# A change to a kernel

A Trainium2 kernel in raw Bass for eight cores. Each change is traced through the code before it is run; then its result is given, and at the end why.

## The inputs

From the reference program:

~~~python
kernel_name = 'mk_seq_preln_d1_jaxref_1024_a85a97'
def setup_inputs(seed: int = 0):
    np.random.seed(seed)
    _w = jnp.asarray
    def _L0_attn_setup():
        import jax, jax.numpy as jnp
        import numpy as np
        DIM = 1024
        NUM_HEADS = 16
        HEAD_DIM = DIM // NUM_HEADS
        SCALE = HEAD_DIM ** (-0.5)
        key = jax.random.key(seed)
        k1, k2, k3 = jax.random.split(key, 3)
        x = jax.random.normal(k1, (4, 2048, DIM), dtype=jnp.float32)
        w_qkv = jax.random.normal(k2, (DIM, 3 * DIM), dtype=jnp.float32) * DIM ** (-0.5)
        b_qkv = jnp.zeros((3 * DIM,), dtype=jnp.float32)
        w_proj = jax.random.normal(k3, (DIM, DIM), dtype=jnp.float32) * DIM ** (-0.5)
        b_proj = jnp.zeros((DIM,), dtype=jnp.float32)
        return {'x': x, 'w_qkv': w_qkv, 'b_qkv': b_qkv, 'w_proj': w_proj, 'b_proj': b_proj}
    _L0_attn_in = _L0_attn_setup()
    def _L0_ffn_setup():
        import jax, jax.numpy as jnp
        import numpy as np
        MANT_BITS = 8
        _PWL_X = jnp.linspace(-4.0, 4.0, 33, dtype=jnp.float32)
        _PWL_Y = 0.5 * _PWL_X * (1.0 + jax.lax.erf(_PWL_X / jnp.sqrt(jnp.float32(2.0))))
        def float2fix(x, mantissa_bits):
            s = jnp.float32(2.0 ** mantissa_bits)
            q = jnp.round(x * s) / s
            return x + jax.lax.stop_gradient(q - x)
        def pwlin_gelu_basic(x, mantissa_bits_in, mantissa_bits_out):
            xq = float2fix(x, mantissa_bits_in)
            y = jnp.interp(xq, _PWL_X, _PWL_Y)
            y = jnp.where(xq > 4.0, xq, jnp.where(xq < -4.0, jnp.float32(0.0), y))
            return float2fix(y, mantissa_bits_out)
        key = jax.random.key(seed)
        k_x, k_w1, k_b1, k_w2, k_b2 = jax.random.split(key, 5)
        dim, ff_dim = (1024, 4096)
        B, S = (32, 512)
        sc1 = 1.0 / np.sqrt(dim)
        sc2 = 1.0 / np.sqrt(ff_dim)
        return {'x': jax.random.normal(k_x, (B, S, dim), dtype=jnp.float32), 'w1': jax.random.uniform(k_w1, (dim, ff_dim), jnp.float32, -sc1, sc1), 'b1': jax.random.uniform(k_b1, (ff_dim,), jnp.float32, -sc1, sc1), 'w2': jax.random.uniform(k_w2, (ff_dim, dim), jnp.float32, -sc2, sc2), 'b2': jax.random.uniform(k_b2, (dim,), jnp.float32, -sc2, sc2)}
    _L0_ffn_in = _L0_ffn_setup()
    _d = {
        "L0_attn_x": _L0_attn_in["x"],
        "L0_attn_w_qkv": _L0_attn_in["w_qkv"],
        "L0_attn_b_qkv": _L0_attn_in["b_qkv"],
        "L0_attn_w_proj": _L0_attn_in["w_proj"],
        "L0_attn_b_proj": _L0_attn_in["b_proj"],
        "L0_ffn_w1": _L0_ffn_in["w1"],
        "L0_ffn_b1": _L0_ffn_in["b1"],
        "L0_ffn_w2": _L0_ffn_in["w2"],
        "L0_ffn_b2": _L0_ffn_in["b2"],
    }
    _x0 = _d["L0_attn_x"]
    _d["L0_attn_x"] = jax.random.normal(jax.random.fold_in(jax.random.key(seed), 1), (16, 2048, 1024), dtype=_x0.dtype)
    del _x0
    return _d
~~~

## The kernel

This version passes the check below. Parts that the changes do not touch are left out, as marked.

~~~python
import contextlib
import numpy as np
import concourse.bass as bass
import concourse.mybir as mybir
from concourse.bass_utils import run_bass_kernel_spmd
F32 = mybir.dt.float32
BF16 = mybir.dt.bfloat16
I32 = mybir.dt.int32
I16 = mybir.dt.int16
AF = mybir.ActivationFunctionType
ALU = mybir.AluOpType
AX = mybir.AxisListType
NSEQ = 2
S = 2048
D = 1024
FF = 4096
NDC = 8
NTT = 16
NPAIR = 8
NG = NSEQ * NPAIR
QB = 256
NQB = S // QB
NKT = S // 128
TB = 512
NB = NSEQ * S // TB
NHM = FF // 128
NHP = NHM // 2
# ... lines 28 to 33 stand in the diff
GUARD = 60.0
class Slots:
    def __init__(self, slots):
        self.free = [(k, None) for k in slots]
    def take(self):
        return self.free.pop(0)
    def give(self, k, user):
        self.free.append((k, user))
class Lane:
    def __init__(self, lo, hi, tasks):
        self.lo, self.hi = lo, hi
        self.tasks = [gen for gen, _ in tasks]
        self.units = sum(n for _, n in tasks)
        self.done = 0
    def step(self, t):
        if t < self.lo:
            return
        if t + 1 >= self.hi:
            yield from self.pump(1 << 30)
        else:
            yield from self.pump(-(-self.units * (t + 1 - self.lo) // (self.hi - self.lo)) - self.done)
    def pump(self, n):
        while n > 0 and self.tasks:
            try:
                got = next(self.tasks[0])
                n -= 1
                self.done += 1
                yield from got
            except StopIteration as e:
                if e.value:
                    yield from e.value
                self.tasks.pop(0)
class Plan:
    def __init__(self):
        self.index = {}
        self.count = {}
        self.bank = {}
        self.bank_prev = {}
        self.slot = {}
# ... lines 73 to 85 stand in the diff
        self.count[kind] = self.count.get(kind, 0) + 1
# ... lines 87 to 93 stand in the diff
        self.later.setdefault(self.clock + dt, []).extend(items)
    def tick(self):
        out = self.later.pop(self.clock, [])
        self.clock += 1
        done = []
        for item in out:
# ... lines 100 to 106 stand in the diff
            return [item] + [("w1load", i) for i in range(5)]
        return [item]
    def load_x(self, unit, ring):
# ... lines 110 to 113 left out
    def transposes(self, unit):
        self.open_bank(unit, self.fbank)
        self.close_bank(unit, self.fbank)
        return unit
    def qk_tile(self, g, which, tb):
        unit = ("qk", g, which, tb)
        self.open_bank(unit, self.fbank)
        for dc in range(NDC - 1):
            yield [("qkm", unit, dc)]
        self.close_bank(unit, self.fbank)
        yield [("qkm", unit, NDC - 1), unit]
    def qk_task(self, g):
        for which in (1, 0):
            for tb in range(4):
                for items in self.qk_tile(g, which, tb):
# ... lines 129 to 137 stand in the diff
    def v_task(self, s, nb, tts):
        for tt in tts:
            unit = ("v", s, nb, tt)
            self.open_bank(unit, self.fbank)
            for dc in range(NDC - 1):
                yield [("vm", unit, dc)]
            self.close_bank(unit, self.fbank)
            items = [("vm", unit, NDC - 1), unit]
# ... lines 146 to 152 left out
        for tt in range(8):
# ... lines 154 to 177 left out
        for item in (("gn", 0, 1), ("gn", 0, 0), ("gd", 0)):
# ... lines 179 to 182 left out
    def ln1_task(self):
        late = None
        for gi in range(4):
            tts = range(4 * gi, 4 * gi + 4)
            yield [self.load_x(("xb", tt), self.xring) for tt in tts]
            for tt in tts:
                yield [("stat1", tt)]
            yield [("rstd1", gi)]
            for tt in tts:
# ... lines 192 to 201 stand in the diff
        for tt in range(3):
            yield [("pl", s, tt)]
        for tt in range(n):
            yield self.proj_load(s, tt, self.xring)
    def proj_rows(self, s, tt):
        items = [self.transposes(("trp", s, tt))]
        return items + [("pl", s, tt + 3)] if tt + 3 < NTT else items
    def proj_task(self, s, ahead, banks):
        yield self.proj_rows(s, 0)
        for tt in range(NTT):
            if tt + 1 < NTT:
                yield self.proj_rows(s, tt + 1)
            for nb in range(2):
                unit = ("proj", s, tt, nb)
                self.open_bank(unit, banks)
                for dc in range(NDC - 1):
                    yield [("projm", unit, dc)]
                self.close_bank(unit, banks)
                items = [("projm", unit, NDC - 1), unit]
                if nb == 1:
                    items.append(("x1", s, tt))
                    self.number(f"xs{self.slot[('xp', s, tt)]}", ("x1", s, tt))
                    self.xring.give(self.slot[("xp", s, tt)], ("x1", s, tt))
                    if tt + ahead < NTT:
                        items += self.proj_load(s, tt + ahead, self.xring)
                yield items
    def ln2_task(self, b, ring):
        s, tb = divmod(b, 4)
        first = [("rstd2", b)]
        late = None
        for i in range(5):
            if i < 4:
# ... lines 234 to 293 stand in the diff
        for items in self.proj_ahead(1, 2):
            yield from items
    def w1_unit(self, k):
        b, hp = divmod(k, NHP)
        for h in range(2):
            for dc in range(NDC - 1):
                yield [("w1m", k, h, dc)]
            yield [("w1m", k, h, NDC - 1), ("w1", k, h)]
    def w2_half(self, b, h):
        j, half = divmod(h, 2)
        tt, nb = divmod(j, 2)
        unit = ("w2", b, tt, nb)
        first = []
# ... lines 307 to 310 left out
        for i in range(15):
            yield first + [("w2m", unit, 16 * half + i)]
            first = []
        items = [("w2m", unit, 16 * half + 15)]
# ... lines 315 to 323 left out
        self.lanes = []
# ... lines 325 to 328 left out
    def ffn_step(self, k):
        b, hp = divmod(k, NHP)
        hh = k - NHP - 1
        pre, fill, post = [], [], []
# ... lines 333 to 346 left out
        for lane in self.lanes:
            pre += lane.step(k)
        n = 0
        while gens:
            left = []
            for gen in gens:
                items = next(gen, None)
# ... lines 354 to 371 left out
    def wait_ge(self, sem, v):
        if v > self.passed.get(sem.name, 0):
            self.passed[sem.name] = v
            self.e.wait_ge(sem, v)
# ... lines 376 to 383 left out
def build():
    nc = bass.Bass("TRN2", target_bir_lowering=False, dynamic_dma_scratch_size=16384)
    plan = Plan()
# ... lines 387 to 404 left out
    es = contextlib.ExitStack()
    with es:
        def sb(name, shape, dt, st=None):
            return (st or es).enter_context(nc.sbuf_tensor(name, shape, dt))
        sem = {name: es.enter_context(nc.semaphore(name)) for name in SEMS}
        identb = sb("identb", [128, 128], BF16)
        ones32 = sb("ones32", [128, 32], BF16)
        onesq = sb("onesq", [128, 128], BF16)
        bqt = sb("bqt", [128, 16], F32)
        b1t = sb("b1t", [128, 32], F32)
        c025 = sb("c025", [128, 1], F32)
        gb = sb("gb", [128, NG], F32)
        gm = sb("gm", [128, 4], F32)
        gmb = sb("gmb", [128, 2], BF16)
# ... lines 419 to 424 left out
        xntm = sb("xntm", [128, 2, 1024], BF16)
        ceps = sb("ceps", [128, 1], F32)
        esX = contextlib.ExitStack()
# ... lines 428 to 436 stand in the diff
        wv = sb("wv", [128, NDC, 512], BF16, esA)
        vt0 = sb("vt0", [128, NTT, 8 * 65], BF16, esA)
        bvbc = sb("bvbc", [128, 1024], F32, esA)
        sq = sb("sq", [128, 4, 512], BF16, esA)
        stg = sb("stg", [128, 2, NDC, 128], BF16, esA)
# ... lines 442 to 451 stand in the diff
        wpj = sb("wpj", [128, NDC, D], BF16, esA)
        xmore = sb("xmore", [128, 1024], F32, esA)
        vt = [vt0, vt1]
        esA.close()
        esB = contextlib.ExitStack()
        w1s = sb("w1s", [128, 5, NDC, 128], BF16, esB)
        w2b = sb("w2b", [128, NHM, D], BF16, esB)
        n16 = sb("n16", [128, 3, 1024], I16, esB)
        nf = sb("nf", [128, 2, 1024], I16, esB)
        g0 = sb("g0", [128, 2, 1024], F32, esB)
        g1 = sb("g1", [128, 2, 1024], F32, esB)
        gbuf0 = sb("gbuf0", [128, NHM, TB], BF16, esB)
        gbuf1 = sb("gbuf1", [128, NHM, TB], BF16, esB)
        t32 = sb("t32", [128, 2, 512], I32, esB)
        b2bc = sb("b2bc", [128, 1024], F32, esB)
        gbuf = [gbuf0, gbuf1]
        esB.close()
        xslot = [xin[:, i, :] for i in range(3)] + [xmore[:]] + [xext[:, i, :] for i in range(4)]
        NROW = {"xa": 0, "xb": 16}
        def evacuated(unit):
            kind = unit[0]
            if kind == "tr0":
                return sem["tr0_a"], ix[unit] + 1
            if kind == "qk" and unit[1] == 0:
                return sem["qk_a"], ix[unit] + 1
            if kind == "qk":
                return sem["qk_v"], ix[unit] + 1 - 8
            return sem[{"tr1": "tr1_v", "tr2": "tr2_v", "trp": "trp_v", "v": "v_v", "gn": "gm_v", "gd": "gg_v", "proj": "proj_v",
                        "w2": "t32_v"}[kind]], ix[unit] + 1
# ... lines 481 to 498 left out
        N_EXP = NG * PAIR
        PV0_END = 12 * PAIR
        def tensor(engine):
            e = Once(engine)
            def bank_free(unit):
# ... lines 504 to 510 stand in the diff
                for c in range(NDC):
                    ins = engine.transpose(pt[:, c * 128:(c + 1) * 128], src[:, c * 128:(c + 1) * 128], identb[:])
                ins.then_inc(signal, 1)
            def qk_matmul(unit, dc):
                _, g, which, tb = unit
                s = g // NPAIR
                if dc == 0:
                    e.wait_ge(sem[f"wqk{g % 2}"], 32 * (g // 2 + 1))
                    if s == 0:
                        e.wait_ge(sem["tr0_a"], 4 * tb + 4)
# ... lines 521 to 527 stand in the diff
            def v_matmul(unit, dc):
                _, s, nb, tt = unit
                if dc == 0:
                    e.wait_ge(sem["wv"], 16 * (2 * s + nb + 1))
                    if s == 0:
                        e.wait_ge(sem["tr0_a"], tt + 1)
# ... lines 534 to 554 stand in the diff
            def guard_norms(unit):
                _, g, which = unit
                bank_free(unit)
# ... lines 558 to 571 stand in the diff
                if kind == "tr0":
                    row_transposes(a, xntm[:, plan.row[a], :], (sem["ap0_a"], a[1] + 1), sem["tr0_mm"])
                elif kind == "tr1":
                    row_transposes(a, xntm[:, plan.row[a], :], (sem["ap1_v"], a[1] + 1), sem["tr1_mm"])
                elif kind == "tr2":
                    b, i = a[1:]
                    if b < 2:
                        row_transposes(a, xntm[:, plan.row[a], :], (sem["ap2_v"], 4 * b + i + 1), sem["tr2_mm"])
                    else:
                        row_transposes(a, xntm[:, plan.row[a], :], (sem["ap2_a"], 4 * b - 8 + i + 1), sem["tr2_mm"])
                elif kind == "trp":
                    n = 16 * a[1] + a[2]
                    row_transposes(a, arow[:, n % 3, :], (sem[f"pl{n % 3}"], 16 * (n // 3 + 1)), sem["trp_mm"])
# ... lines 585 to 595 left out
                    w1_matmul(*a[1:])
                elif kind == "w2m":
                    w2_matmul(a[1], a[2])
# ... lines 599 to 615 stand in the diff
            def product(n):
                g, m = divmod(n, PAIR)
                t, j = divmod(n, NKS)
# ... lines 619 to 634 stand in the diff
                ins.then_inc(sem["pv_mm"], 1)
            def w1_matmul(k, h, dc):
                b, hp = divmod(k, NHP)
                i = 2 * k + h
                if dc == 0:
                    e.wait_ge(sem[f"w1in{i % 5}"], 16 * (i // 5 + 1))
                    e.wait_ge(sem["tr2_v"], 4 * b + 4)
                    if k < 2:
# ... lines 643 to 649 stand in the diff
            def w2_matmul(unit, hm):
                _, b, tt, nb = unit
                if hm == 0:
# ... lines 653 to 674 stand in the diff
        def vector(engine):
            e = Once(engine)
            chain = [0]
            stat_n = [0]
            def linked(ins):
                ins.then_inc(sem["chain_v"], 1)
# ... lines 681 to 709 left out
            def stats0(gi):
                sl = slice(4 * gi, 4 * gi + 4)
# ... lines 712 to 719 left out
            def apply(unit, row, unit_x, ready, done):
                j = plan.row[unit]
                k = plan.slot[unit_x]
                e.wait_ge(*ready)
                row_free(e, row)
# ... lines 725 to 731 stand in the diff
                _, g, which, tb = unit
                dst = (qp, kp)[which][:, g % 3, tb * 512:(tb + 1) * 512]
                n = ix[unit]
                e.wait_ge(*evacuated(unit))
                if n >= 8:
                    _, gg, ww, _ = plan_qk[n - 8 if n < 12 else n - 4]
                    e.wait_ge(sem["gn_mm"], ix[("gn", gg, ww)] + 1)
                engine.tensor_tensor(squares(n), dst, dst, ALU.mult).then_inc(sem["sq_v"], 1)
            def item(a):
# ... lines 741 to 746 left out
                elif kind == "rstd1":
                    sl = slice(16 + 4 * a[1], 20 + 4 * a[1])
                    e.wait_ge(sem["st1_v"], 4 * a[1] + 4)
                    rstd(lnst[:, sl, :], lnr[:, sl, :], 1.0, sem["rs1_v"])
# ... lines 751 to 756 left out
                elif kind == "qk":
                    _, g, which, tb = a
                    p = g % NPAIR
                    if g > 0:
                        e.wait_ge(sem["qk_mm"], ix[a] + 1)
                        e.wait_ge(sem["consts"], 32)
# ... lines 763 to 775 stand in the diff
                    e.wait_ge(sem["ones_v"], 2)
                    if s == 1:
                        e.wait_ge(sem["pv_mm"], (4 + 4 * nb) * PAIR)
# ... lines 779 to 792 stand in the diff
                elif kind == "b1":
                    e.wait_ge(sem["later"], 48)
                    engine.tensor_scalar(b1t[:], b1t[:], 256.0, None, ALU.mult).then_inc(sem["b1_v"], 1)
                elif kind == "b2":
                    e.wait_ge(sem["b2in"], 16)
                    engine.tensor_scalar(b2bc[:], b2bc[:], 256.0, None, ALU.mult).then_inc(sem["b2_v"], 1)
                elif kind == "trp":
# ... lines 800 to 802 left out
                    row_copy(a, pl[:, n % 4, :, :], sem["trp_mm"], sem["trp_v"])
                elif kind == "proj":
# ... lines 805 to 814 stand in the diff
                    engine.tensor_tensor(xslot[k][:, cols], xslot[k][:, cols], bpbc[:, cols], ALU.add
                                         ).then_inc(sem["x1_v"], 1)
                elif kind == "x1":
                    _, s, tt = a
                    e.wait_ge(sem["x1_v"], 2 * (16 * s + tt) + 2)
                    row_stats(plan.slot[("xp", s, tt)], st2[:, 16 * s + tt, :], sem["st2_v"])
                elif kind == "rstd2":
                    sl = slice(4 * a[1], 4 * a[1] + 4)
                    e.wait_ge(sem["st2_v"], 4 * a[1] + 4)
                    rstd(st2[:, sl, :], lnr[:, sl, :], 256.0, sem["rs2_v"])
# ... lines 825 to 827 left out
                elif kind == "tr2":
                    _, b, i = a
                    if b >= 2:
                        e.wait_ge(sem["w1_mm"], NHM * (b - 1))
# ... lines 832 to 834 left out
                    row_copy(a, xn2[:, b % 2, :, i * 128:(i + 1) * 128], sem["tr2_mm"], sem["tr2_v"])
                elif kind == "w1" and a[2] == 1:
                    parts(a[1])
                elif kind == "act":
                    interpolate(a[1])
# ... lines 840 to 846 stand in the diff
                if t >= 4:
                    e.wait_ge(sem[f"att_st{t % 4}"], 16 * (t // 4))
                engine.tensor_tensor(att[:, t % 4, :, :], o[:, :, 0:64],
                                     rc[:, t % 2, :].rearrange("q (j c) -> q j c", c=1).to_broadcast([128, 4, 64]),
                                     ALU.mult).then_inc(sem["att_v"], 1)
            def parts(k):
# ... lines 853 to 859 left out
                engine.tensor_scalar(nf[:, k % 2, :], n16[:, nb3, :], -64, None, ALU.bitwise_and).then_inc(sem["nf_v"], 1)
# ... lines 861 to 863 left out
            def interpolate(k):
# ... lines 865 to 876 left out
                e.wait_ge(sem["exp_a"], N_EXP)
# ... lines 878 to 886 left out
            def add_out(a):
                _, b, tt, nb = a
                j = ix[a]
                k = plan.slot[("xr", b, tt)]
# ... lines 891 to 897 stand in the diff
                engine.scalar_tensor_tensor(xslot[k][:, cols], t32[:, j % 2, :], 1.0 / 256.0, xslot[k][:, cols],
                                            ALU.mult, ALU.add).then_inc(sem["res_v"], 1)
            engine.memset(onesq[:], 1.0 / 32.0)
            engine.memset(c025[:], 0.25)
            engine.memset(ceps[:], EPS)
            engine.memset(ones32[:], 1.0).then_inc(sem["const_v"], 1)
            for v_ in vt:
                engine.memset(v_[:].rearrange("q t (h j) -> q t h j", j=65)[:, :, :, 64:65], 1.0
# ... lines 906 to 917 stand in the diff
            for pre, fill, post in plan.ffn:
                for a in pre + fill + post:
                    item(a)
        def scalar(engine):
            e = Once(engine)
            def item(a):
                kind = a[0]
                if kind == "stats0":
                    sl = slice(4 * a[1], 4 * a[1] + 4)
                    e.wait_ge(sem["const_v"], 1)
                    e.wait_ge(sem["st0_v"], 4 * a[1] + 4)
                    engine.activation(lnr[:, sl, 1], lnst[:, sl, 1], AF.Sqrt, bias=ceps[:, 0:1]
                                      ).then_inc(sem["sqrt_a"], 1)
                elif kind == "ap0":
                    apply(a, ("xa", a[1]), (sem["rs0_v"], a[1] // 4 + 1), sem["ap0_a"])
                elif kind == "ap2" and a[1] >= 2:
# ... lines 934 to 940 stand in the diff
                elif kind == "qk" and a[1] == 0:
# ... lines 942 to 948 stand in the diff
                    if a[2] == 0 and a[1] > 0:
                        gelus(a[1] - 1)
                elif kind == "gelu":
                    gelus(a[1])
            def apply(unit, unit_x, ready, done):
                j = plan.row[unit]
                k = plan.slot[unit_x]
                e.wait_ge(*ready)
                e.wait_ge(*x_in(unit_x))
                row_free(e, unit)
                r = lnr[:, LN_AT(unit), :]
                engine.activation(xntm[:, j, :], xslot[k], AF.Identity, bias=r[:, 1:2], scale=r[:, 0:1]).then_inc(done, 1)
# ... lines 961 to 967 stand in the diff
                e.wait_ge(sem["w1_mm"], 2 * k + h + 1)
# ... lines 969 to 975 stand in the diff
                if k >= 2:
                    e.wait_ge(sem["act_v"], k - 1)
                engine.activation(g0[:, k % 2, :], nf[:, k % 2, :], AF.Gelu, bias=0.0, scale=1.0 / 256.0)
                engine.activation(g1[:, k % 2, :], nf[:, k % 2, :], AF.Gelu, bias=c025[:, 0:1], scale=1.0 / 256.0
# ... lines 980 to 989 stand in the diff
                for a in pre + fill + post:
                    item(a)
        def gpsimd(engine):
            e = Once(engine)
            def item(a):
# ... lines 995 to 1002 left out
                elif kind == "load_wv":
                    s, nb = a[1:]
                    e.wait_ge(sem["v_mm"], ix[("v", *((s, 0) if nb else (s - 1, 1)), NTT - 1)] + 1)
                    wv_in(nb)
                elif kind == "load_later":
                    engine.dma_start(out=bpbc[:], in_=bproj.partition_broadcast(128)).then_inc(sem["later"], 16)
                    engine.dma_start(out=b1t[:], in_=b1.rearrange("(c q) -> q c", q=128),
                                     allow_slow_non_contiguous=True).then_inc(sem["later"], 16)
                    engine.dma_start(out=wpj[:], in_=wproj.rearrange("(c q) n -> q c n", q=128)
                                     ).then_inc(sem["later"], 16)
                elif kind == "cast_w1":
                    hm = a[1]
# ... lines 1015 to 1017 left out
                elif kind == "load_xn":
                    tb = a[1]
                    e.wait_ge(sem["stg0"], 16 * (2 * tb + 2))
                    e.wait_ge(sem["stg1"], 16 * (2 * tb + 2))
                    e.wait_ge(sem["qk_mm"], ix[("qk", NPAIR - 1, 0, tb)] + 1)
                    e.wait_ge(sem["v_mm"], 2 * NTT)
                    engine.dma_start(out=xn[:, :, tb * 512:(tb + 1) * 512], in_=xnd[tb]).then_inc(sem[f"xn{tb}"], 16)
# ... lines 1025 to 1028 left out
            def wqk_in(g):
                p, k = g % NPAIR, g % 2
                for i in range(2):
                    engine.dma_start(out=wqk[:, k, i, :, :],
                                     in_=wqkv[:, i * D + p * 128:i * D + (p + 1) * 128].rearrange(
                                         "(c q) n -> q c n", q=128)).then_inc(sem[f"wqk{k}"], 16)
            def wv_in(nb):
                engine.dma_start(out=wv[:], in_=wqkv[:, 2 * D + nb * 512:2 * D + (nb + 1) * 512].rearrange(
                    "(c q) n -> q c n", q=128)).then_inc(sem["wv"], 16)
# ... lines 1038 to 1051 left out
        def sync(engine):
            e = Once(engine)
            def load_row(unit, src):
# ... lines 1055 to 1069 left out
                engine.dma_start(out=xslot[k], in_=src).then_inc(sem[f"xl{k}"], 16)
# ... lines 1071 to 1078 left out
            def item(a):
# ... lines 1080 to 1086 left out
                elif kind in ("xc", "xr"):
                    s, tb = divmod(a[1], 4)
                    row = tb * TB + a[2] * 128
# ... lines 1090 to 1096 left out
                elif kind == "pl":
                    _, s, tt = a
# ... lines 1099 to 1106 left out
                elif kind == "x1":
                    _, s, tt = a
# ... lines 1109 to 1116 left out
                    e.wait_ge(sem["att_v"], NG * NQB)
# ... lines 1118 to 1122 left out
                    e.wait_ge(sem["att_v"], t + 1)
# ... lines 1124 to 1127 left out
                elif kind == "w2" and a[3] == 1:
                    _, b, tt, nb = a
# ... lines 1130 to 1154 left out
        rows = [u for u in ROWS(plan)]
# ... lines 1156 to 1196 left out
    for pre, fill in plan.att:
# ... lines 1198 to 1200 left out
    for pre, fill, post in plan.ffn:
# ... lines 1202 to 1226 left out
~~~

## The check

Each version is built for the chip and then run in the instruction-level simulator with its race detector on. The run must end, and the outputs must be finite and agree with the reference within bounds. A version can fail by a data race, a semaphore race, a deadlock, NaN or inf, wrong values, a read of memory that it has not written, or a refusal by the build. The simulator fills memory that was never written with NaN and refuses most reads of bytes that still belong to an earlier tile. The race detector takes semaphore waits and drains, with what follows from them, as order. Queue order serves between TensorE's matmuls and transposes, except in the row-tile case below; on another engine it does not order a compute instruction's write after an earlier compute instruction's read, whatever the distance. It also counts as data races, when nothing orders them, two engines on one PSUM bank and 32-partition quadrant, reads included; two matmuls from different row tiles of one tiling mode into one bank and quadrant; and two Pool instructions in which different Q7 cores both read or both write the same 16 partitions, the cores being counted from each operand's start partition. A wait on an engine's compute instruction covers its earlier compute instructions. Most reads of SBUF or PSUM bytes last written under another tensor's name are refused, padding included.

## Change 1, to the kernel above

~~~diff
--- before.py
+++ after.py
@@ -28,6 +28,11 @@
 NKS = NKT // 2
 PAIR = NQB * NKS
 NST = NB * NHP
+NDS = NG * PAIR // 2
+GDS = PAIR // 2
+QUOTA = 4
+B_PV = 6
+B_FILL = 7
 SCALE = 64.0 ** -0.5
 EPS = 1e-5
 RSQ_MAGIC = 1597463007.0
@@ -73,13 +78,19 @@
         self.slot_prev = {}
         self.row = {}
         self.later = {}
+        self.small = []
         self.clock = 0
-        self.fbank = Slots(range(2))
-        self.obank = Slots(range(2))
+        self.open_unit = None
+        self.closed = False
+        self.fbank = Slots([4, 5, B_FILL])
         self.xring = Slots(range(8))
         self.pro = list(self.prologue())
-        self.att = [self.att_step(n) for n in self.att_steps()]
+        self.pro_users = [u for k, u in self.fbank.free if k != B_FILL]
+        self.fbank.free = [(k, u) for k, u in self.fbank.free if k == B_FILL]
+        self.att = [self.att_step(d) for d in self.att_steps()]
         self.after_att = list(self.between())
+        self.fbank.free.append((5, None))
+        self.obank = Slots([B_PV, 4])
         self.ffn = [self.ffn_step(k) for k in self.ffn_steps()]
     def number(self, kind, key):
         self.index[(kind, *key)] = self.count.get(kind, 0)
@@ -87,7 +98,10 @@
     def open_bank(self, unit, ring):
         k, prev = ring.take()
         self.bank[unit], self.bank_prev[unit] = k, prev
+        self.open_unit = unit
     def close_bank(self, unit, ring):
+        self.open_unit = None
+        self.closed = True
         self.number(unit[0], unit[1:])
         ring.give(self.bank[unit], unit)
     def at(self, dt, *items):
@@ -100,7 +114,7 @@
             done.extend(self.now(item))
         return done
     def now(self, item):
-        if item[0] in ("gn", "gd"):
+        if item[0] in ("gn", "gd", "tr1", "tr2"):
             self.open_bank(item, self.fbank)
             self.close_bank(item, self.fbank)
         elif item[0] == "w1first":
@@ -129,9 +143,9 @@
                     if items[-1][0] == "qk" and which == 0 and g == NPAIR - 1:
                         items = items + [("load_xn", tb)]
                     if len(items) > 1 and tb == 3:
-                        self.at(2, ("gn", g, which))
+                        self.at(1, ("gn", g, which))
                         if which == 0:
-                            self.at(10, ("gd", g))
+                            self.at(3, ("gd", g))
                             if g + 2 < NG:
                                 items = items + [("load_wqk", g + 2)]
                     yield items
@@ -192,10 +206,11 @@
                 yield [("ap1", tt)]
                 self.xring.give(self.slot[("xb", tt)], ("ap1", tt))
                 if late is not None:
-                    yield [self.transposes(("tr1", late))]
+                    self.small.append(("tr1", late))
+                    yield []
                 late = tt
+        self.small.append(("tr1", late))
         yield []
-        yield [self.transposes(("tr1", late))]
     def proj_load(self, s, tt, ring):
         return [self.load_x(("xp", s, tt), ring)]
     def proj_ahead(self, s, n):
@@ -234,60 +249,85 @@
                 first.append(self.load_x(("xc", b, i), ring))
                 yield first
                 first = []
-            if late is not None:
+            if late is not None and b < 2:
+                self.small.append(("tr2", b, late))
+                yield []
+            elif late is not None:
                 yield [self.transposes(("tr2", b, late))]
             if i < 4:
                 yield [("ap2", b, i)]
                 ring.give(self.slot[("xc", b, i)], ("ap2", b, i))
                 late = i
-    def pause(self, n):
-        for _ in range(n):
-            yield []
     def ffn_start(self):
-        self.at(16, ("w1first",))
+        self.at(8, ("w1first",))
         yield []
     def att_steps(self):
         qk, v = self.qk_task, self.v_task
-        self.lanes = [
-            Lane(0, 6 * PAIR - 1, [(qk(1), 64), (v(0, 1, range(0, 4)), 32), (qk(2), 64), (v(0, 1, range(4, 8)), 32),
-                                   (qk(3), 64), (v(0, 1, range(8, 12)), 32), (qk(4), 64),
-                                   (v(0, 1, range(12, 16)), 32), (qk(5), 64), (qk(6), 64), (qk(7), 64)]),
-            Lane(PAIR // 2, 6 * PAIR - 64, [(self.ln1_task(), 58)]),
-            Lane(6 * PAIR + 6, 8 * PAIR - 16, [(v(1, 0, range(16)), 128), (qk(8), 64)]),
-        ]
+        self.first = [(GDS * max(g - 2, 0), qk(g)) for g in (1, 2, 3, 4)] + [
+            (4 * GDS - 8, qk(5)), (4 * GDS, qk(6)), (5 * GDS, qk(7)), (6 * GDS - 6, v(1, 0, range(16))),
+            (6 * GDS, qk(8)), (7 * GDS, qk(9)), (8 * GDS + 1, v(1, 1, range(16)))]
+        self.first += [(GDS * (g - 2), qk(g)) for g in range(10, 16)] + [(0, self.ffn_start())]
+        self.second = [(0, v(0, 1, range(16))), (8 * GDS + 3, self.proj_task(0, 2, self.fbank))]
+        self.rows = [(2, 2, self.ln1_task()), (NDS - 64, 2, self.ln2_task(0, self.xring)),
+                     (NDS - 64, 2, self.ln2_task(1, self.xring))]
         self.over = False
         self.w2n = 0
-        for n in range(NG * PAIR):
-            if n == 6 * PAIR:
+        for d in range(NDS):
+            if d == 6 * GDS:
                 self.xext_users = [u for k, u in self.xring.free if k >= 4]
                 self.xring.free = [(k, u) for k, u in self.xring.free if k < 4]
-            if n == 8 * PAIR:
-                self.lanes.append(Lane(n, NG * PAIR - 8, [
-                    (qk(9), 64), (v(1, 1, range(0, 4)), 32), (qk(10), 64), (v(1, 1, range(4, 8)), 32),
-                    (qk(11), 64), (v(1, 1, range(8, 12)), 32), (qk(12), 64), (v(1, 1, range(12, 16)), 32),
-                    (qk(13), 64), (qk(14), 64), (self.proj_ahead(0, 2), 5), (self.pause(24), 24), (qk(15), 64),
-                    (self.ffn_start(), 1), (self.proj_task(0, 2, self.fbank), 272)]))
-            if n == 14 * PAIR + 16:
-                self.lanes.append(Lane(n, NG * PAIR - 4, [(self.ln2_task(0, self.xring), 12),
-                                                          (self.ln2_task(1, self.xring), 12)]))
-            yield n
-    def att_step(self, n):
-        g, m = divmod(n, PAIR)
+            yield d
+        assert not self.first and not self.second and not self.rows and not self.small and self.open_unit is None
+    def fill_step(self, d):
+        self.closed = False
+        if self.open_unit is None and self.small:
+            return self.now(self.small.pop(0))
+        out = []
+        if self.open_unit is None:
+            ready = [row for row in (self.first, self.second) if row and row[0][0] <= d]
+            if not ready:
+                return out
+            self.source = ready[0]
+        n = 0
+        while n < QUOTA and not self.closed:
+            try:
+                got = next(self.source[0][1])
+            except StopIteration:
+                self.source.pop(0)
+                if not self.source or self.source[0][0] > d:
+                    return out
+                continue
+            n += 1
+            out += got
+        return out
+    def att_step(self, d):
+        g, m = divmod(d, GDS)
         pre, fill = [], []
         if m == 0 and 1 <= g <= 11:
             pre += [("cast_w1", hm) for hm in range(3 * g - 3, min(3 * g, NHM))]
-        if n == PAIR:
+        if d == GDS:
             pre.append(("b1",))
-        if self.over and n % 6 == 0 and self.w2n < NHM:
+        if self.over and d % 3 == 0 and self.w2n < NHM:
             pre.append(("w2load", self.w2n))
             self.w2n += 1
-        for item in self.tick():
-            self.over = self.over or item[0] == "w1first"
-            pre.append(item)
-        for lane in self.lanes:
-            fill += lane.step(n)
-        if n > 1 and n % NKS == 1:
-            self.later.setdefault(self.clock + 1, []).append(("tail", n // NKS - 1))
+        if d == 8 * GDS:
+            for items in self.proj_ahead(0, 2):
+                pre += items
+        for item in self.later.pop(self.clock, []):
+            if item[0] in ("gn", "gd"):
+                self.small.append(item)
+            else:
+                self.over = self.over or item[0] == "w1first"
+                pre += self.now(item)
+        self.clock += 1
+        fill += self.fill_step(d)
+        if self.rows and d >= self.rows[0][0] and d % self.rows[0][1] == 0 and not any(u[0][:2] == "tr" for u in self.small):
+            try:
+                fill += next(self.rows[0][2])
+            except StopIteration:
+                self.rows.pop(0)
+        if d % 4 == 1 and d >= 5:
+            self.later.setdefault(self.clock, []).append(("tail", (d - 5) // 4))
         return pre, fill
     def between(self):
         yield ("tail", NG * NQB - 1)
@@ -428,9 +468,7 @@
         xext = sb("xext", [128, 4, 1024], F32, esX)
         esX.close()
         xn2 = sb("xn2", [128, 2, NDC, TB], BF16)
-        pS = es.enter_context(nc.psum_tensor("pS", [128, 2, 1024], F32))
-        pO = es.enter_context(nc.psum_tensor("pO", [128, 2, 512], F32))
-        pF = es.enter_context(nc.psum_tensor("pF", [128, 2, 512], F32))
+        ps = es.enter_context(nc.psum_tensor("ps", [128, 8, 512], F32))
         esA = contextlib.ExitStack()
         xn = sb("xn", [128, NDC, S], BF16, esA)
         wqk = sb("wqk", [128, 2, 2, NDC, 128], BF16, esA)
@@ -442,10 +480,9 @@
         vt1 = sb("vt1", [128, NTT, 8 * 65], BF16, esA)
         qp = sb("qp", [128, 3, S], BF16, esA)
         kp = sb("kp", [128, 3, S], BF16, esA)
-        PT = sb("PT", [128, 4, 1024], BF16, esA)
+        PT = sb("PT", [128, 6, 1024], BF16, esA)
         att = sb("att", [128, 4, 4, 64], BF16, esA)
         rc = sb("rc", [128, 2, 4], F32, esA)
-        sb("gap", [128, 704], F32, esA)
         arow = sb("arow", [128, 3, 1024], BF16, esA)
         bpbc = sb("bpbc", [128, 1024], F32, esA)
         pl = sb("pl", [128, 4, NPAIR, 128], BF16, esA)
@@ -504,7 +541,7 @@
                 if plan.bank_prev[unit] is not None:
                     e.wait_ge(*evacuated(plan.bank_prev[unit]))
             def row_transposes(unit, src, ready, signal):
-                pt = pF[:, plan.bank[unit], :].bitcast(BF16)
+                pt = ps[:, plan.bank[unit], :].bitcast(BF16)
                 e.wait_ge(sem["ident"], 16)
                 e.wait_ge(*ready)
                 bank_free(unit)
@@ -521,7 +558,7 @@
                     else:
                         e.wait_ge(sem[f"xn{tb}"], 16)
                     bank_free(unit)
-                ins = engine.matmul(pF[:, plan.bank[unit], :], wqk[:, g % 2, which, dc, :],
+                ins = engine.matmul(ps[:, plan.bank[unit], :], wqk[:, g % 2, which, dc, :],
                                     xn[:, dc, tb * 512:(tb + 1) * 512], start=(dc == 0), stop=(dc == NDC - 1))
                 if dc == NDC - 1:
                     ins.then_inc(sem["qk_mm"], 1)
@@ -534,21 +571,20 @@
                     else:
                         e.wait_ge(sem[f"xn{tt // 4}"], 16)
                     bank_free(unit)
-                ins = engine.matmul(pF[:, plan.bank[unit], :], xn[:, dc, tt * 128:(tt + 1) * 128], wv[:, dc, :],
+                ins = engine.matmul(ps[:, plan.bank[unit], :], xn[:, dc, tt * 128:(tt + 1) * 128], wv[:, dc, :],
                                     start=(dc == 0), stop=(dc == NDC - 1))
                 if dc == NDC - 1:
                     ins.then_inc(sem["v_mm"], 1)
             def proj_matmul(unit, dc):
                 _, s, tt, nb = unit
                 i = (16 * s + tt) % 4
-                bank = pF if s == 0 else pO
                 if dc == 0:
                     e.wait_ge(sem["later"], 48)
                     e.wait_ge(sem["trp_v"], 16 * s + tt + 1)
                     bank_free(unit)
                     if s == 1 and tt == 0:
                         e.wait_ge(sem["att_v"], NG * NQB)
-                ins = engine.matmul(bank[:, plan.bank[unit], :], pl[:, i, dc, :], wpj[:, dc, nb * 512:(nb + 1) * 512],
+                ins = engine.matmul(ps[:, plan.bank[unit], :], pl[:, i, dc, :], wpj[:, dc, nb * 512:(nb + 1) * 512],
                                     start=(dc == 0), stop=(dc == NDC - 1))
                 if dc == NDC - 1:
                     ins.then_inc(sem["proj_mm"], 1)
@@ -558,14 +594,14 @@
                 e.wait_ge(sem["const_v"], 1)
                 for j in range(4):
                     e.wait_ge(sem["sq_v"], ix[("qk", g, which, j)] + 1)
-                    ins = engine.matmul(pF[32 * j:32 * j + 32, plan.bank[unit], :], ones32[:],
+                    ins = engine.matmul(ps[32 * j:32 * j + 32, plan.bank[unit], :], ones32[:],
                                         squares(ix[("qk", g, which, j)]), start=True, stop=True,
                                         tile_position=(0, 32 * j))
                 ins.then_inc(sem["gn_mm"], 1)
             def guard_sum(unit):
                 bank_free(unit)
                 e.wait_ge(sem["gmb_v"], ix[unit] + 1)
-                engine.matmul(pF[:, plan.bank[unit], 0:1], onesq[:], gmb[:, 0:1], start=True, stop=True
+                engine.matmul(ps[:, plan.bank[unit], 0:1], onesq[:], gmb[:, 0:1], start=True, stop=True
                               ).then_inc(sem["gd_mm"], 1)
             def item(a):
                 kind = a[0]
@@ -599,17 +635,20 @@
             def scores(n):
                 g, m = divmod(n, PAIR)
                 qb, j = divmod(m, NKS)
-                r, sl = g % 3, n % 2
+                r, sl = g % 3, n % 3
                 cols = slice(qb * QB, (qb + 1) * QB)
                 e.wait_ge(*qk_out(g, 0, qb // 2))
                 e.wait_ge(*qk_out(g, 1, j // 2))
-                if n >= 2:
-                    e.wait_ge(sem["exp_a"], n - 1)
+                if n >= 3:
+                    e.wait_ge(sem["exp_a"], n - 2)
+                if n == 2:
+                    for u in plan.pro_users:
+                        e.wait_ge(*evacuated(u))
                 for i in range(2):
                     kt = 2 * j + i
                     for h in range(2):
                         rows = slice(64 * h, 64 * h + 64)
-                        ins = engine.matmul(pS[:, sl, h * 512 + i * QB:h * 512 + (i + 1) * QB],
+                        ins = engine.matmul(ps[:, 2 * sl + h, i * QB:(i + 1) * QB],
                                             kp[rows, r, kt * 128:(kt + 1) * 128], qp[rows, r, cols],
                                             start=True, stop=True, skip_group_check=True)
                 ins.then_inc(sem["sc_mm"], 1)
@@ -619,16 +658,16 @@
                 s, p = divmod(g, NPAIR)
                 nb, head = divmod(2 * p, 8)
                 e.wait_ge(sem["exp_a"], n + 1)
-                if j == 0 and t >= 2:
-                    e.wait_ge(sem["att_v"], t - 1)
+                if j == 0 and t >= 1:
+                    e.wait_ge(sem["att_v"], t)
                 for i in range(2):
                     kt = 2 * j + i
                     e.wait_ge(*evacuated(("v", s, nb, kt)))
                     for h in range(2):
                         for qt in range(2):
                             at = h * 512 + i * QB + qt * 128
-                            ins = engine.matmul(pO[:, t % 2, (qt * 2 + h) * 65:(qt * 2 + h + 1) * 65],
-                                                PT[:, n % 4, at:at + 128],
+                            ins = engine.matmul(ps[:, B_PV, (qt * 2 + h) * 65:(qt * 2 + h + 1) * 65],
+                                                PT[:, n % 6, at:at + 128],
                                                 vt[nb][:, kt, (head + h) * 65:(head + h + 1) * 65],
                                                 start=(kt == 0 and h == 0 and qt == 0), stop=(kt == NKT - 1),
                                                 skip_group_check=True)
@@ -643,7 +682,7 @@
                         e.wait_ge(sem["exp_a"], N_EXP)
                     else:
                         e.wait_ge(sem["n16_a"], 2 * (k - 2) + 2)
-                ins = engine.matmul(pS[:, k % 2, h * 512:(h + 1) * 512], w1s[:, i % 5, dc, :], xn2[:, b % 2, dc, :],
+                ins = engine.matmul(ps[:, 2 * (k % 2) + h, :], w1s[:, i % 5, dc, :], xn2[:, b % 2, dc, :],
                                     start=(dc == 0), stop=(dc == NDC - 1))
                 if dc == NDC - 1:
                     ins.then_inc(sem["w1_mm"], 1)
@@ -653,22 +692,24 @@
                     bank_free(unit)
                     e.wait_ge(sem["w2in"], 16 * NHM)
                 e.wait_ge(sem["act_v"], b * NHP + hm // 2 + 1)
-                ins = engine.matmul(pO[:, plan.bank[unit], :], gbuf[b % 2][:, hm, tt * 128:(tt + 1) * 128],
+                ins = engine.matmul(ps[:, plan.bank[unit], :], gbuf[b % 2][:, hm, tt * 128:(tt + 1) * 128],
                                     w2b[:, hm, nb * 512:(nb + 1) * 512], start=(hm == 0), stop=(hm == NHM - 1))
                 if hm == NHM - 1:
                     ins.then_inc(sem["w2_mm"], 1)
             for a in plan.pro:
                 item(a)
-            for n, (pre, fill) in enumerate(plan.att):
+            for d, (pre, fill) in enumerate(plan.att):
                 for a in pre:
                     item(a)
-                scores(n)
-                if n >= 2:
-                    product(n - 2)
+                scores(2 * d)
+                scores(2 * d + 1)
+                if d >= 2:
+                    product(2 * d - 4)
+                    product(2 * d - 3)
                 for a in fill:
                     item(a)
-            product(NG * PAIR - 2)
-            product(NG * PAIR - 1)
+            for n in range(NG * PAIR - 4, NG * PAIR):
+                product(n)
             for pre, fill, post in plan.ffn:
                 for a in pre + fill + post:
                     item(a)
@@ -725,7 +766,7 @@
                 r = lnr[:, LN_AT(unit), :]
                 engine.tensor_scalar(xntm[:, j, :], xslot[k], r[:, 0:1], r[:, 1:2], ALU.mult, ALU.add).then_inc(done, 1)
             def row_copy(unit, dst, mm, done):
-                pt = pF[:, plan.bank[unit], :].bitcast(BF16)
+                pt = ps[:, plan.bank[unit], :].bitcast(BF16)
                 e.wait_ge(mm, ix[unit] + 1)
                 engine.tensor_copy(dst, pt.rearrange("q (c w) -> q c w", w=128)).then_inc(done, 1)
             def square(unit):
@@ -763,13 +804,13 @@
                         if g >= 3:
                             e.wait_ge(sem["sc_mm"], (g - 2) * PAIR)
                         engine.tensor_scalar((qp, kp)[which][:, g % 3, tb * 512:(tb + 1) * 512],
-                                             pF[:, plan.bank[a], :], bqt[:, which * 8 + p:which * 8 + p + 1], None,
+                                             ps[:, plan.bank[a], :], bqt[:, which * 8 + p:which * 8 + p + 1], None,
                                              ALU.add).then_inc(sem["qk_v"], 1)
                     square(a)
                 elif kind == "v":
                     _, s, nb, tt = a
                     dst = vt[nb][:, tt, :].rearrange("q (h j) -> q h j", j=65)[:, :, 0:64]
-                    src = pF[:, plan.bank[a], :].rearrange("q (h j) -> q h j", j=64)
+                    src = ps[:, plan.bank[a], :].rearrange("q (h j) -> q h j", j=64)
                     add = bvbc[:, nb * 512:(nb + 1) * 512].rearrange("q (h j) -> q h j", j=64)
                     e.wait_ge(sem["v_mm"], ix[a] + 1)
                     e.wait_ge(sem["consts"], 32)
@@ -779,14 +820,14 @@
                     engine.tensor_tensor(dst, src, add, ALU.add).then_inc(sem["v_v"], 1)
                 elif kind == "gn":
                     e.wait_ge(sem["gn_mm"], ix[a] + 1)
-                    engine.tensor_reduce(gm[:, a[2]:a[2] + 1], pF[:, plan.bank[a], :], AX.X, ALU.max
+                    engine.tensor_reduce(gm[:, a[2]:a[2] + 1], ps[:, plan.bank[a], :], AX.X, ALU.max
                                          ).then_inc(sem["gm_v"], 1)
                 elif kind == "gd":
                     g = a[1]
                     e.wait_ge(sem["gm_v"], max(ix[("gn", g, 0)], ix[("gn", g, 1)]) + 1)
                     engine.tensor_tensor(gmb[:, 0:1], gm[:, 0:1], gm[:, 1:2], ALU.add).then_inc(sem["gmb_v"], 1)
                     e.wait_ge(sem["gd_mm"], ix[a] + 1)
-                    engine.tensor_scalar(gm[:, 2:3], pF[:, plan.bank[a], 0:1], -0.5 * SCALE * 1.02, GUARD,
+                    engine.tensor_scalar(gm[:, 2:3], ps[:, plan.bank[a], 0:1], -0.5 * SCALE * 1.02, GUARD,
                                          ALU.mult, ALU.add).then_inc(sem["gg_v"], 1)
                     e.wait_ge(sem["gg_v"], ix[a] + 1)
                     engine.tensor_scalar(gb[:, g:g + 1], gm[:, 2:3], 0.0, None, ALU.min).then_inc(sem["gb_v"], 1)
@@ -805,10 +846,9 @@
                     _, s, tt, nb = a
                     k = plan.slot[("xp", s, tt)]
                     cols = slice(nb * 512, (nb + 1) * 512)
-                    bank = pF if s == 0 else pO
                     e.wait_ge(sem["proj_mm"], ix[a] + 1)
                     e.wait_ge(*x_in(("xp", s, tt)))
-                    engine.tensor_tensor(xslot[k][:, cols], bank[:, plan.bank[a], :], xslot[k][:, cols], ALU.add
+                    engine.tensor_tensor(xslot[k][:, cols], ps[:, plan.bank[a], :], xslot[k][:, cols], ALU.add
                                          ).then_inc(sem["proj_v"], 1)
                     e.wait_ge(sem["later"], 48)
                     e.wait_ge(sem["proj_v"], ix[a] + 1)
@@ -840,7 +880,7 @@
                 elif kind == "w2":
                     add_out(a)
             def normalize(t):
-                o = pO[:, t % 2, 0:260].rearrange("q (j c) -> q j c", c=65)
+                o = ps[:, B_PV, 0:260].rearrange("q (j c) -> q j c", c=65)
                 e.wait_ge(sem["pv_mm"], (t + 1) * NKS)
                 engine.reciprocal(rc[:, t % 2, :], o[:, :, 64]).then_inc(sem["rec_v"], 1)
                 e.wait_ge(sem["rec_v"], t + 1)
@@ -891,7 +931,7 @@
                 cols = slice(nb * 512, (nb + 1) * 512)
                 e.wait_ge(sem["w2_mm"], j + 1)
                 e.wait_ge(sem["b2_v"], 1)
-                engine.tensor_tensor(t32[:, j % 2, :], pO[:, plan.bank[a], :], b2bc[:, cols], ALU.add
+                engine.tensor_tensor(t32[:, j % 2, :], ps[:, plan.bank[a], :], b2bc[:, cols], ALU.add
                                      ).then_inc(sem["t32_v"], 1)
                 e.wait_ge(sem["t32_v"], j + 1)
                 e.wait_ge(*x_in(("xr", b, tt)))
@@ -906,12 +946,11 @@
                               ).then_inc(sem["ones_v"], 1)
             for a in plan.pro:
                 item(a)
-            done = 0
-            for n, (pre, fill) in enumerate(plan.att):
+            for d, (pre, fill) in enumerate(plan.att):
                 for a in pre:
                     item(a)
-                if n > 1 and n % NKS == 1:
-                    normalize(n // NKS - 1)
+                if d >= 5 and d % 4 == 1:
+                    normalize((d - 5) // 4)
                 for a in fill:
                     item(a)
             normalize(NG * NQB - 1)
@@ -934,7 +973,7 @@
                     e.wait_ge(sem["rs2_v"], a[1] + 1)
                     apply(a, ("xc", a[1], a[2]), x_in(("xc", a[1], a[2])), sem["ap2_a"])
                 elif kind == "tr0":
-                    pt = pF[:, plan.bank[a], :].bitcast(BF16)
+                    pt = ps[:, plan.bank[a], :].bitcast(BF16)
                     e.wait_ge(sem["tr0_mm"], a[1] + 1)
                     engine.copy(xn[:, :, a[1] * 128:(a[1] + 1) * 128], pt.rearrange("q (c w) -> q c w", w=128)
                                 ).then_inc(sem["tr0_a"], 1)
@@ -942,7 +981,7 @@
                     _, g, which, tb = a
                     e.wait_ge(sem["qk_mm"], ix[a] + 1)
                     e.wait_ge(sem["consts"], 32)
-                    engine.activation((qp, kp)[which][:, 0, tb * 512:(tb + 1) * 512], pF[:, plan.bank[a], :],
+                    engine.activation((qp, kp)[which][:, 0, tb * 512:(tb + 1) * 512], ps[:, plan.bank[a], :],
                                       AF.Identity, bias=bqt[:, which * 8:which * 8 + 1]).then_inc(sem["qk_a"], 1)
                 elif kind == "w1":
                     fixed(a[1], a[2])
@@ -961,7 +1000,8 @@
             def exps(g, n):
                 e.wait_ge(sem["sc_mm"], n + 1)
                 e.wait_ge(sem["gb_v"], g + 1)
-                engine.activation(PT[:, n % 4, :], pS[:, n % 2, :], AF.Exp, bias=gb[:, g:g + 1], scale=SCALE
+                sl = n % 3
+                engine.activation(PT[:, n % 6, :].rearrange("q (h n) -> q h n", h=2), ps[:, 2 * sl:2 * sl + 2, :], AF.Exp, bias=gb[:, g:g + 1], scale=SCALE
                                   ).then_inc(sem["exp_a"], 1)
             def fixed(k, h):
                 hm = 2 * (k % NHP) + h
@@ -969,7 +1009,7 @@
                 e.wait_ge(sem["b1_v"], 1)
                 if k >= 3:
                     e.wait_ge(sem["act_v"], k - 2)
-                engine.activation(n16[:, k % 3, h * 512:(h + 1) * 512], pS[:, k % 2, h * 512:(h + 1) * 512],
+                engine.activation(n16[:, k % 3, h * 512:(h + 1) * 512], ps[:, 2 * (k % 2) + h, :],
                                   AF.Identity, bias=b1t[:, hm:hm + 1], scale=1.0).then_inc(sem["n16_a"], 1)
             def gelus(k):
                 e.wait_ge(sem["nf_v"], k + 1)
@@ -980,10 +1020,11 @@
                                   ).then_inc(sem["gelu_a"], 1)
             for a in plan.pro:
                 item(a)
-            for n, (pre, fill) in enumerate(plan.att):
+            for d, (pre, fill) in enumerate(plan.att):
                 for a in pre:
                     item(a)
-                exps(n // PAIR, n)
+                exps(d // GDS, 2 * d)
+                exps(d // GDS, 2 * d + 1)
                 for a in fill:
                     item(a)
             for pre, fill, post in plan.ffn:
~~~

### Trace

1. The hunks in order.
 - Constants: NDS = 16·64/2 = 512, GDS = 32, QUOTA 4, B_PV 6, B_FILL 7 (PAIR = 8·8 = 64).
 - Plan: fbank becomes banks 4, 5, 7 for the prologue, then only 7 for attention; after `between` bank 5 is appended; obank is 6, 4.
 - `now` opens banks for tr1 and tr2; the gn/gd delays shrink; tr1 and tr2 (b<2) go through `small`.
 - Lanes are replaced by `first`, `second`, `rows` and `fill_step`.
 - PSUM: pS, pO, pF become one `ps` [128, 8, 512] F32, 16 KiB, all eight banks.
 - SBUF: PT goes from 4 to 6 slots (+4096 B), gap is removed (−2816 B).
 - Tensor: three score slots, PV in one bank, products two double-steps late.
 - Vector and scalar: the same renames, normalize at d%4==1, exps two per step.

2. Space. Region A grows by 4096 − 2816 = 1280 B per partition. The sum cannot be formed because lines 387 to 404 and 419 to 424 are left out. The gap tensor, however, placed A names relative to B names: esA.close() then esB reuses the same addresses. Which A bytes lie beneath which B tensor matters for the waits on w1s, w2b and others.

3. The B layout by hand, from the A base. w1s is 5·8·128·2 = 10240 B; w2b is 32·1024·2 = 65536, ending at 75776; n16 is 6144, ending at 81920; nf is 4096, 86016; g0 is 8192, 94208; g1 is 8192, 102400; gbuf0 is 32768, 135168; gbuf1 is 32768, 167936; t32 is 4096, 172032; b2bc is 4096, 176128.

4. The A layout after the change. xn is 8·2048·2 = 32768; wqk is 2·2·8·128·2 = 8192, 40960; wv is 8192, 49152; vt0 is 16·520·2 = 16640, 65792; bvbc is 4096, 69888; sq is 4096, 73984; stg is 4096, 78080; vt1 is 16640, 94720; qp is 12288, 107008; kp is 12288, 119296; PT is 12288, 131584; att is 2048, 133632; rc is 32, 133664; arow is 6144, 139808; bpbc is 4096, 143904; pl is 8192, 152096; wpj is 16384, 168480; xmore is 4096, 172576. Before, PT ended at 127488, rc at 129568, gap at 132384, arow at 138528, pl at 150816, wpj at 167200, xmore at 171296.

5. Which B tensors move over live A tensors? gbuf0 spans 102400 to 135168: formerly it covered kp, PT, att, rc, gap and 2784 B of arow; now kp, PT, att, rc and 1504 B of arow. gbuf1 spans 135168 to 167936: formerly arow, bpbc, pl and wpj up to 167200, then 736 B of xmore; now the rest of arow, bpbc, pl and wpj up to 167936. So t32 (167936 to 172032) formerly covered xmore only and now covers the last 544 B of wpj (to 168480) and xmore. b2bc (172032 to 176128) formerly touched nothing of A; 171296 was the end. Now it covers xmore's last 544 B, 172032 to 172576.

6. Does b2bc against xmore harm? xmore is xslot 3, used by the x rows in xring: slots 0 to 2 in xin, 3 in xmore, 4 to 7 in xext. After d == 6·GDS only slots below 4 stay, so xmore is used through proj_task(0) and the ln2 tasks, and perhaps through proj s=1 and the FFN. The load of b2bc is in lines left out (`b2`). Whether slot 3 is dropped before the FFN is in lines 290 to 328, unprinted in part. xmore and t32 overlapped before also, so slot 3 must be retired before t32's first write, at the first w2. b2bc's load is the earlier one: the item ("b2",) waits on b2in, whose issue is not shown.

7. The base for the overlap is esA entry: w1s first. esX closes before; xn2 is allocated after esX at the same level, so the base is common to A and B. The stack arithmetic of step 4 stands provided no A or B tensor stands in the omitted lines 442 to 451; the diff prints those as vt1 through pl. Alignment padding of rc (32 B) changes nothing of size.

8. The bank plan. Scores slot sl = n%3 uses banks 0/1, 2/3, 4/5. Prologue users of 4 and 5 are `pro_users`; n == 2 waits their evacuation. If one is None, `evacuated(None)` would fail, but with three slots cycling through at least 16 tr0 units each has a user. Scores(n≥3) waits exp_a ≥ n−2, meaning exp n−3 finished. That frees the slot.

9. PT slot n%6: exp n overwrites what product n−6 read. Exps waits sc_mm ≥ n+1. Scores(2d) on TensorE come after product(2d−5) in issue order, since step d−1 issues products 2d−6 and 2d−5. For exp 2d: product 2d−6 precedes; for exp 2d+1: product 2d−5 precedes. A wait on an engine's compute instruction covers its earlier compute instructions, so this closes.

10. PV: product n waits exp_a ≥ n+1. For j = 0, t ≥ 1 waits att_v ≥ t, normalize t−1 finished. At d=6, product(8) needs att_v 1. Normalize(0) sits on vector at d=5, needing pv_mm ≥ 8, the products 0 to 7 issued by d=5 (2d−3 = 7). Vector runs it at d=5 before its fill. Vector pre at d=5 and 6 contains only items depending on earlier tensor steps, except gn/gd: those ride `fill`. Normalize at d=5 needs tensor step d=5, whose products precede fill. No cycle there.

11. Does fill deadlock on bank 7? Each unit's opening waits its predecessor's evacuation. A gd fill: tensor waits gmb_v; vector forms gmb from gm_v, earlier. Fine. Square for qk needs `gn_mm` of an earlier unit's group: g's gn enters `small` by `at(1)` and leaves when no unit is open. gn(g,1) is thus after the qk tb==3, while the next unit (which=0, tb=0) may have opened first? fill_step breaks at closed, and open_unit is None next step; at(1) then delivers the item at which tick? `at` stores at clock+1; the clock is incremented before fill_step, so att_step d sets clock d+1, and the item is popped at step d+2. One unit may therefore open at d+1. The sq slots number 4; with qk n=4 (next unit) written over squares slot before gn reads? squares is unprinted; n ≥ 8 implies eight slots, and `n - 8 if n < 12 else n - 4` means from 12 on only four slots.

12. Follow that for n ≥ 12, g = 1, which=0 (n = 12 to 15): square(12) waits gn_mm of unit n−4 = 8's group (1,1). Vector waits; tensor must issue gn(1,1) without needing that square. Tensor issues qk n=12 at d+1, d+2 (8 matmuls, QUOTA 4). At d+2 the gn is in small, but open; it goes at d+3. Vector at d+2 runs the item qk n=12: evacuates (qk_v), then square waits gn_mm, which tensor issues at step d+3. gn itself waits bank_free(qk n=12), satisfied by qk_v, before the square. Between, tensor at d+3 runs scores(2d+6), scores(2d+7) and products 2d+2, 2d+3 first. Could those need vector work behind the blocked square? A product with j==0 needs att_v of normalize t−1, which vector does at a step with d%4==1. Step D%4==1 normalizes; the product with j=0 is at 2D'−4 ≡ 0 mod 8, D'%4==2. If d+2 has residue r, the normalize at D=d+2 comes before fill, and at D=d+3 lies after the blocked square; its product is at d+4, after gn at d+3. So no cycle.

13. The scores in step d+3 need exp_a from scalar, whose `pre`/`fill` items (w1, ap2 b≥2, g=0 qk) do not wait for vector in attention beyond gb_v. gb of g is due before step 32g. For g+1 tasks queued at GDS·(g−2), qk(g) takes 16 steps plus, so gd is early; qk(1), at step 0, is finished near 18 and gd near 23, before 32. qk_out likewise.

14. The normalize order and v: v(0,1) is in `second`, first executed when `first` is not ready; group 4 (nb=1) starts at step 128. qk(1), qk(2) at 0 to 32 of work, qk(3) at 32, qk(4) at 64, so gaps at 50 to 64 and so on give v 32 steps in total before 120; row transposes take some. v has 16 units of 2 steps. Gaps: 36 used by 1 and 2 plus small, then qk(3) about 19 steps to about 57, v 57 to 64, qk(4) 64 to 83, v 83 to 120. Enough.

15. The remaining open place is step 6: moved overlaps of b2bc over xmore and t32 over wpj. wpj's last reader is proj s=1, before any w2; t32's write needs w2_mm on the in-order TensorE, which closes it. For b2bc the load is hidden; its placement cannot be read.

16. Forecast. No printed line yields a fault. The riskiest new access is the PT reuse at six slots, closed by sc_mm after product 2d−5; the residual doubt is b2bc over xmore.

Verdict before the run: it passes the check (chance of passing: 66 in 100).

### Result

The version deadlocked.

~~~text
DeadlockException: Deadlock detected!
simulate(): machine quiescent with 5 timeline(s) still parked — deadlock:
  Core 0: PE waits for DVE, DVE waits for PE.
  Core 0: PE is stuck at I-4366 (EventSemaphore, just before kernel.py:597): tr1_v (Sem169) is 8 and must be >= 9. DVE I-23851 (TensorCopy, kernel.py:771) would add 1, but comes 4 instructions after I-23847, where DVE is stuck; 7 more instructions would add to it.
  Core 0: DVE is stuck at I-23847 (EventSemaphore, just before kernel.py:780): gn_mm (Sem145) is 8 and must be >= 9. PE I-4374 (Matmult, kernel.py:597) would add 1, but comes 8 instructions after I-4366, where PE is stuck; 23 more instructions would add to it.
  Core 0: ACT is stuck at I-28390 (EventSemaphore, just before kernel.py:1004): sc_mm (Sem147) is 156 and must be >= 157. PE I-4379 (Matmult, kernel.py:651) would add 1, but comes 13 instructions after I-4366, where PE is stuck; 867 more instructions would add to it.
  Core 0: SP is stuck at I-146 (EventSemaphore, just before kernel.py:1136): tr1_v (Sem169) is 8 and must be >= 9. DVE I-23851 (TensorCopy, kernel.py:771) would add 1, but comes 4 instructions after I-23847, where DVE is stuck; 7 more instructions would add to it.
  Core 0: PL is stuck at I-1427 (EventSemaphore, just before kernel.py:1073): qk_mm (Sem143) is 37 and must be >= 40. PE I-4436 (Matmult, kernel.py:561) would add 1, but comes 70 instructions after I-4366, where PE is stuck; 90 more instructions would add to it.
~~~

## Trying a fix

PE waits tr1_v 9 in guard_norms of gn(4,1), index 8; DVE waits gn_mm 9 in square of qk(4,0,0), n = 36. Change 1's one queue `small` held tr1 number 8 before gn(4,1). Both engines ran qk(4,0,0), tr1, gn(4,1): DVE's tr1 copy stands behind the square that needs gn(4,1), and gn needs the bank that copy frees. Step 12 assumed gn next. A repair must put gn and gd before queued transposes; keeping the order at the queue's front suffices. Recounting step 14 shows a second schedule fault: with transposes and idle steps, v(0,1) starts near step 89 and has 13 units done when qk(5) takes over at 120; its last three follow qk(6), but product(262) needs the fourteenth at step 133. qk(5) must start later.

~~~diff
--- before.py
+++ after.py
@@ -265,5 +265,5 @@
         qk, v = self.qk_task, self.v_task
         self.first = [(GDS * max(g - 2, 0), qk(g)) for g in (1, 2, 3, 4)] + [
-            (4 * GDS - 8, qk(5)), (4 * GDS, qk(6)), (5 * GDS, qk(7)), (6 * GDS - 6, v(1, 0, range(16))),
+            (4 * GDS, qk(5)), (4 * GDS, qk(6)), (5 * GDS, qk(7)), (6 * GDS - 6, v(1, 0, range(16))),
             (6 * GDS, qk(8)), (7 * GDS, qk(9)), (8 * GDS + 1, v(1, 1, range(16)))]
         self.first += [(GDS * (g - 2), qk(g)) for g in range(10, 16)] + [(0, self.ffn_start())]
@@ -316,5 +316,5 @@
         for item in self.later.pop(self.clock, []):
             if item[0] in ("gn", "gd"):
-                self.small.append(item)
+                self.small.insert(0, item)
             else:
                 self.over = self.over or item[0] == "w1first"
~~~

gn leaves at the first closed bank, at most one unit after its last tile, and gd arrives two steps after gn, so their order holds. v(0,1) then ends near step 125. qk(5), qk(6) and qk(7) end near 144, 163 and 182, before 160, 192 and 224. No space total changes. The residual risks are the unprinted waits around b2bc over xmore and the weight loads near the end. Chance of passing: 66 in 100.

The patched version failed with a data race.

~~~text
RaceCondition: Single-core race (core 0)
WRITE(b2bc) without proper synchronization with prior op WRITE(xmore) that updates xl3 to 176, but this WRITE only waited on xl3 >= 160. Both are SDMA packets (numbered per (queue, engine) ring, over the whole run, in the order their producers registered them): prior is packets on HWDGE queue of SP (qSPDynamicHW) engines 0,1,2,3,4,5,6,7,8,9,10,11,12,13,14,15 (#257 on engine 0); current is packets on HWDGE queue of SP (qSPDynamicHW) engines 0,1,2,3,4,5,6,7,8,9,10,11,12,13,14,15 (#266 on engine 0): same ring (engine 0), but no packet from #257 up to (not including) #266 carries DMB or WB, and a  [cut]
[cut]
~~~

### A second try, on top of the first

The run shows neither the deadlock nor the schedule fault; a race they hid now shows, the doubt of the trace's steps 6 and 15. The message, cut at its end, has the b2bc load order itself after xl3 160 while the eleventh load of slot 3, xmore, raises xl3 to 176. Change 1 grew PT by 4096 B and dropped the 2816 B `gap`, so xmore's end rose 1280 B, from 171296 to 172576 above the common base; b2bc starts at 172032. Its load, free of region A before, needs no wait for xmore there, so a repair must restore disjoint bytes: 544 B before b2bc. Padding keeps every other overlap in place. t32 also newly covers wpj's last 544 B, but each t32 write waits for w2_mm, after all projection matmuls in TensorE order.

~~~diff
--- before.py
+++ after.py
@@ -501,4 +501,5 @@
         gbuf1 = sb("gbuf1", [128, NHM, TB], BF16, esB)
         t32 = sb("t32", [128, 2, 512], I32, esB)
+        sb("gap", [128, 136], F32, esB)
         b2bc = sb("b2bc", [128, 1024], F32, esB)
         gbuf = [gbuf0, gbuf1]
~~~

b2bc moves to 172576, exactly where xmore ends, so its load meets no byte of region A and needs no new wait. Region B grows to 176672 B per partition. The printed tensors outside it leave a few KiB under the usable space, but omitted declarations take some of that, so an allocation refusal is possible though unlikely. Other races late in the run, behind this one, are the larger risk. Chance of passing: 77 in 100.

The patched version passed the check.

The run confirms that deadlock and race are gone; the patched version was not run on a chip. The `qk(5)` hunk was not tested alone, so the shortage is recounted, not proven. "must put gn and gd" is too strong: `square` waits for `gn_mm` alone. The patches cure the faults, giving up eight steps of `qk(5)` and 544 B per partition. Moving the `b2bc` load, unprinted, behind the last use of `xmore`, with a wait for that use, could replace the padding. So "must restore disjoint bytes" is too strong as well. That all projection matmuls come before the first `w2` matmul, on which the second try rests for `t32` over `wpj`, depends on lines that are left out; the run reported no race there.

## Why change 1 failed

A wait blocks what follows it on its engine. So the engine that empties the bank a unit needs must reach that copy before it blocks on the unit's own result. The Trainium skill's TensorE and PSUM pages give VectorE a strict FIFO queue and MATMULs program order, so a chip should be expected to hang too (inferred, not run). Before the change two fill banks rotated, which likely protected the norm.

The race has its own rule: within one DMA ring a write after an earlier write is not ordered, so it needs a wait or disjoint bytes.

The trace in hindsight. Step 12 went wrong. It found the right pair of waits, but wrote "it goes at d+3" and "gn itself waits bank_free(qk n=12), satisfied by qk_v". That assumes `small` holds nothing but the norm. `self.small.append(("tr1", late))` in `ln1_task` and `return self.now(self.small.pop(0))` show that a transpose can stand ahead. `now` opens bank 7 for it, so `bank_prev` of the norm becomes that transpose.

Only the first case, n = 12, was traced; a later trip such as n = 36 with a row pending would have shown it. Step 11 asked whether a unit opens before the norm and rightly said yes.

Step 14 ends with "Enough", but counts the row transposes only as "some" and leaves out the idle steps; no run tested that shortage by itself. Step 5 leaves out `qp`, whose last 4608 B lie under `gbuf0` before and after the change.

Steps 6 and 15 found the overlap of `b2bc` with `xmore` and left it open, and step 16 ranked the PT reuse above it. The run after the first try showed that the overlap races. In the patched version `b2bc` starts where `xmore` ends.

To carry over. When a change cuts a rotating pool of PSUM banks to one and feeds it from a shared queue, list for each queued unit every unit that can stand ahead of it. Then check that the consumer's in-order engine can free that predecessor before it blocks on the unit itself. When the change also resizes a region whose addresses are reused, treat each new overlap as a fault until a wait or an explicit drain, or an order that follows from one, is found for it.
